# A change to a kernel

A Trainium2 kernel in raw Bass. Each change is traced through the code before it is run; then its result is given, and at the end why.

## The inputs

From the reference program:

~~~python
kernel_name = 'mk_xattn_seq_d4_seqx_r8_687a22'
~~~

The reference program's inputs, by name, type and shape:

~~~text
x: float32 [4, 256, 256]
ctx_2048: float32 [4, 64, 256]
mask_BxS2_ik0: int32 [4, 64]
mask_BxS2_bf1: bool [4, 64]
L0_xattn_q_w: float32 [256, 256]
L0_xattn_q_b: float32 [256]
L0_xattn_kv_w: float32 [256, 512]
L0_xattn_kv_b: float32 [512]
L0_xattn_out_w: float32 [256, 256]
L0_xattn_out_b: float32 [256]
L0_xattn_postnorm_w: float32 [256]
L0_xattn_mlp_w1: float32 [256, 1024]
L0_xattn_mlp_b1: float32 [1024]
L0_xattn_mlp_w2: float32 [1024, 256]
L0_xattn_mlp_b2: float32 [256]
L1_xattn_ln1_scale: float32 [256]
L1_xattn_ln1_offset: float32 [256]
L1_xattn_wq1: float32 [256, 2048]
L1_xattn_bq1: float32 [2048]
L1_xattn_wk1: float32 [256, 2048]
L1_xattn_bk1: float32 [2048]
L1_xattn_wv1: float32 [256, 2048]
L1_xattn_bv1: float32 [2048]
L1_xattn_wo1: float32 [2048, 256]
L1_xattn_bo1: float32 [256]
L1_xattn_bias_k1: float32 [1, 1, 16, 128]
L1_xattn_bias_v1: float32 [1, 1, 16, 128]
L1_xattn_ln2_scale: float32 [256]
L1_xattn_ln2_offset: float32 [256]
L1_xattn_wq2: float32 [256, 2048]
L1_xattn_bq2: float32 [2048]
L1_xattn_wk2: float32 [256, 2048]
L1_xattn_bk2: float32 [2048]
L1_xattn_wv2: float32 [256, 2048]
L1_xattn_bv2: float32 [2048]
L1_xattn_wo2: float32 [2048, 256]
L1_xattn_bo2: float32 [256]
L1_xattn_bias_k2: float32 [1, 1, 16, 128]
L1_xattn_bias_v2: float32 [1, 1, 16, 128]
L1_xattn_ln_mlp_scale: float32 [256]
L1_xattn_ln_mlp_offset: float32 [256]
L1_xattn_w_fc1: float32 [256, 1024]
L1_xattn_b_fc1: float32 [1024]
L1_xattn_w_fc2: float32 [1024, 256]
L1_xattn_b_fc2: float32 [256]
L2_xattn_ln1_w: float32 [256]
L2_xattn_ln1_b: float32 [256]
L2_xattn_q_w: float32 [256, 256]
L2_xattn_q_b: float32 [256]
L2_xattn_k_w: float32 [256, 256]
L2_xattn_k_b: float32 [256]
L2_xattn_v_w: float32 [256, 256]
L2_xattn_v_b: float32 [256]
L2_xattn_cproj_w: float32 [256, 256]
L2_xattn_cproj_b: float32 [256]
L2_xattn_ln2_w: float32 [256]
L2_xattn_ln2_b: float32 [256]
L2_xattn_fc_w: float32 [256, 1024]
L2_xattn_fc_b: float32 [1024]
L2_xattn_proj_w: float32 [1024, 256]
L2_xattn_proj_b: float32 [256]
L3_xattn_ln1_scale: float32 [256]
L3_xattn_ln1_offset: float32 [256]
L3_xattn_wq1: float32 [256, 2048]
L3_xattn_bq1: float32 [2048]
L3_xattn_wk1: float32 [256, 2048]
L3_xattn_bk1: float32 [2048]
L3_xattn_wv1: float32 [256, 2048]
L3_xattn_bv1: float32 [2048]
L3_xattn_wo1: float32 [2048, 256]
L3_xattn_bo1: float32 [256]
L3_xattn_bias_k1: float32 [1, 1, 16, 128]
L3_xattn_bias_v1: float32 [1, 1, 16, 128]
L3_xattn_ln2_scale: float32 [256]
L3_xattn_ln2_offset: float32 [256]
L3_xattn_wq2: float32 [256, 2048]
L3_xattn_bq2: float32 [2048]
L3_xattn_wk2: float32 [256, 2048]
L3_xattn_bk2: float32 [2048]
L3_xattn_wv2: float32 [256, 2048]
L3_xattn_bv2: float32 [2048]
L3_xattn_wo2: float32 [2048, 256]
L3_xattn_bo2: float32 [256]
L3_xattn_bias_k2: float32 [1, 1, 16, 128]
L3_xattn_bias_v2: float32 [1, 1, 16, 128]
L3_xattn_ln_mlp_scale: float32 [256]
L3_xattn_ln_mlp_offset: float32 [256]
L3_xattn_w_fc1: float32 [256, 1024]
L3_xattn_b_fc1: float32 [1024]
L3_xattn_w_fc2: float32 [1024, 256]
L3_xattn_b_fc2: float32 [256]
~~~

## The kernel

This version passes the check below. Parts that the changes do not touch are left out, as marked.

~~~python
import numpy as np
from contextlib import ExitStack
import concourse.bass as bass
from concourse import mybir
F32 = mybir.dt.float32
F32R = mybir.dt.float32r
I32 = mybir.dt.int32
U8 = mybir.dt.uint8
ACT = mybir.ActivationFunctionType
ALU = mybir.AluOpType
AX = mybir.AxisListType
P = 128
D = 256
DH = D // P
B = 4
S = 256
C = 64
TOK = B * S
TILES = TOK // P
H = 16
PAIRS = H // 2
HD = 16
HK = 128
F = 1024
FT = F // P
KEYS0 = S + C
VO = HD + 1
MASKED = -1.0e30
WIDTH = 4 * D
RING = 3
ATTN = [("L1", 1), ("L1", 2), ("L3", 1), ("L3", 2)]
COLS = {}
def _col(name, n):
    COLS[name] = (sum(w for _, w in COLS.values()), n)
# ... lines 35 to 60 left out
NCOLS = sum(w for _, w in COLS.values())
ROWS = ["L0_out_b", "L0_mlp_b2", "L1_b_fc2", "L2_cproj_b", "L2_proj_b", "L3_b_fc2"]
UPDATES = [("L0", TILES), ("M0", B), ("T0", TILES), ("T1", TILES), ("M1", B),
           ("L2", TILES), ("M2", B), ("T2", TILES), ("T3", TILES), ("M3", B)]
def rows_before(phase):
    n = 0
    for name, k in UPDATES:
        if name == phase:
            return n
        n += k
    return n
def norms_before(phase):
    n = 0
    for name, k in UPDATES[1:]:
        if name == phase:
            return n
        n += k
    return n
def build(nc, t):
    ctx = ExitStack()
    with ctx:
        def sb(name, shape, dt=F32):
            return ctx.enter_context(nc.sbuf_tensor(name, shape, dt))
        def sem(name):
            return ctx.enter_context(nc.semaphore(name))
# ... lines 86 to 99 left out
        arena = sb("arena", [P, 16384])
        A = arena[:, 0:8192].rearrange("p (d g r s k) -> p d g r s k", d=DH, g=2, r=PAIRS, s=4)
        VW = arena[:, 8192:16384].rearrange("p (b r n) -> p b r n", b=B, r=PAIRS)
# ... lines 103 to 106 left out
        vw0 = arena[:, 9728:10240].rearrange("p (d n) -> p d n", d=DH)
        ow0 = arena[:, 10240:10752].rearrange("p (d n) -> p d n", d=DH)
        copies_f = arena[:, 10752:11264].rearrange("p (w c n) -> p w c n", w=2, c=2)
        x0 = arena[:, 11264:13312].rearrange("p (t n) -> p t n", t=TILES)
        VC0 = arena[:, 13312:14336].rearrange("p (b r c) -> p b r c", b=B, r=PAIRS)
        prob0 = arena[:, 14336:14336 + 3 * 2 * KEYS0].rearrange("p (k n) -> p k n", k=3)
        HL = sb("HL", [P, DH, 2, KEYS0 + S], F32R)
        copies = sb("copies", [P, 2, 2, P], F32R)
        KQ = sb("KQ", [P, 3, 2, KEYS0], F32R)
        kq_full = sb("kq_full", [P, 2, KEYS0])
        KC = arena[:, 5632:9728].rearrange("p (m b n) -> p m b n", m=4, b=B)
        VC = sb("VC", [P, B, PAIRS, 2, VO])
        ctxD = sb("ctxD", [P, DH, B, 2 * C])
        Ab = sb("Ab", [P, DH, 2, H])
        cb = sb("cb", [2, 2, PAIRS, 4, C], F32R)
        cbb = sb("cbb", [2, 2, H], F32R)
        cb_round = sb("cb_round", [2, B * C + 1], F32R)
        VWb = sb("VWb", [VO, 2, D])
        bvz = sb("bvz", [P, H, VO])
        bo = sb("bo", [1, 4, D])
        ring = sb("ring", [P, RING, WIDTH])
        wp2 = ring[:, 0:2, :]
        vw2 = ring[:, 2, :].rearrange("p (w d n) -> p w d n", w=2, d=DH)
        w1 = sb("w1", [P, DH, F])
        w2 = sb("w2", [P, FT, D])
        KT = sb("KT", [P, 2, B * C + 1])
        split_a = HL[:, :, :, :].rearrange("p m c n -> p (m c n)")
        VT = split_a[:, 0:4 * B * C].rearrange("p (k c n) -> p k c n", k=2, c=2)
        wo = split_a[:, 4 * B * C:4 * B * C + 4 * D].rearrange("p (k c n) -> p k c n", k=2, c=2)
        bvs = KQ[:, :, :, :].rearrange("p k w n -> p (k w n)")[:, 0:2 * H * VO].rearrange("p (c n) -> p c n", c=2)
        z = sb("z", [P, 2, 2, D])
        hT = sb("hT", [P, 2, DH, 2 * P])
        stat = sb("stat", [P, 2, 2, 6])
        mv = sb("mv", [P, 2, 2, 2])
        var = sb("var", [P, 2, 2])
        rstd = sb("rstd", [P, 2, 2])
        neg_half = sb("neg_half", [P, 2])
        sq = sb("sq", [P, D])
        PN = H * C + H + 1
# ... lines 146 to 156 left out
        ps = ctx.enter_context(nc.psum_tensor("ps", [P, 8, 512], F32))
# ... lines 158 to 184 left out
        kq_ready = sem("kq_ready")
        pv0_ps = sem("pv0_ps")
        o0_ready = sem("o0_ready")
        rinv0_ready = sem("rinv0_ready")
        w0_pool = sem("w0_pool")
        t0_ps = sem("t0_ps")
        pt0_ready = sem("pt0_ready")
        kv_ps = sem("kv_ps")
        k_ready = sem("k_ready")
        kb_ready = sem("kb_ready")
        v_ready = sem("v_ready")
        v_rest = sem("v_rest")
        wo_ready = sem("wo_ready")
        wo_rest = sem("wo_rest")
        bv_ready = sem("bv_ready")
        bv_rest = sem("bv_rest")
        a_ps = sem("a_ps")
        a_ready = sem("a_ready")
        vw_ps = sem("vw_ps")
        vw_act = sem("vw_act")
        vw_dve = sem("vw_dve")
        head_used = sem("head_used")
        vwb_ps = sem("vwb_ps")
# ... lines 208 to 235 left out
        zmT_ps = sem("zmT_ps")
        hm_ready = sem("hm_ready")
        f1_ps = sem("f1_ps")
        hid_ready = sem("hid_ready")
        f2_ps = sem("f2_ps")
        dve_step = sem("dve_step")
        def col(name, i=0, n=1):
            at = COLS[name][0] + i
            return cols[:, at:at + n]
        HALF = H // 2 * C
        def jobs():
            out = []
            for b in range(B):
                out.append(("vc", 0, b, 0))
                for g in (2 * b, 2 * b + 1):
                    out.append(("v0", 0, g, 0))
            for m in range(4):
                out.append(("kc", 1, m, 0))
            for b in range(B):
                out.append(("vc", 1, b, 0))
            return out
        JOBS = jobs()
        NJ = len(JOBS)
        NJ0 = NJ - 8
        def job_bank(n):
            return 4 + n if n < 3 else 7 if n < NJ0 else (n - NJ0) % 7
        def act_jobs(n):
            return (n + 1) // 2
        BASE_BANK = (7, 7, 4, 5)
        OUT0 = 2 * PAIRS + 4
        block = ctx.enter_context(nc.Block())
        MLPS = {"M0": ("L0", 0), "M1": ("L1", 1), "M2": ("L2", 2), "M3": ("L3", 3)}
        @block.sync
        def _(sp):
# ... lines 270 to 283 left out
            def load_mlp(l):
                if l > 0:
                    sp.wait_ge(rows_done, rows_before(f"M{l - 1}") + B)
                sp.dma_start(w1[:, :, :], t["w1"][l]).then_inc(in_mlp, 16)
                sp.dma_start(w2[:, :, :], t["w2"][l]).then_inc(in_mlp, 16)
            def load_keys(a):
                if a > 0:
                    sp.wait_ge(vwb_ps, 2 * a - 1)
                sp.dma_start(bvz[:, :, :], t["bvz"][a]).then_inc(in_bv, 16)
                for h in range(H):
                    n = a * H + h
                    if n >= RING:
                        sp.wait_ge(head_used, n - RING + 1)
                    sp.dma_start(ring[:, n % RING, :], t["heads"][a, h]).then_inc(in_ring[n % RING], 16)
            load_mlp(0)
            load_keys(0)
# ... lines 300 to 314 left out
        def _(pool):
# ... lines 316 to 325 left out
            g.memset(prob[:, :, PN - 1:PN], 1.0).then_inc(pool_set, 1)
            pool.wait_ge(pool_set, 10)
            g.affine_select(out=ident[:, :], in_=ident[:, :], compare_op=ALU.not_equal, fill=1.0,
                            base=0, pattern=[[-1, P]], channel_multiplier=1).then_inc(pool_set, 1)
# ... lines 330 to 334 left out
            g.affine_select(out=perm[:, H:VO], in_=perm[:, H:VO], compare_op=ALU.not_equal, fill=1.0,
                            base=-H, pattern=[[-1, 1]], channel_multiplier=1).then_inc(pool_set, 1)
            g.memset(e16[:, HD:VO], 1.0).then_inc(pool_set, 1)
            g.memset(e16q[:, :].rearrange("p (q r) -> p q r", q=4)[:, :, HD:HD + 1], 1.0).then_inc(pool_set, 1)
            g.memset(e48[:, :].rearrange("p (q r) -> p q r", q=2)[:, :, 48:49], 1.0).then_inc(pool_set, 1)
            pool.wait_ge(pool_set, 17)
            g.memset(VC[0:C, :, :, 0, HD:VO], 1.0).then_inc(pool_set, 1)
            pool.wait_ge(pool_set, 18)
            g.memset(VC[C:P, :, :, 1, HD:VO], 1.0).then_inc(pool_set, 1)
            pool.wait_ge(pool_set, 19)
            g.memset(neg_half[:, :], -0.5).then_inc(consts_ready, 1)
            pool.wait_ge(consts_ready, 1)
            def add_row(dst, n, name):
                g.tensor_tensor(dst[:, n, :], x[:, n, :], brow[:, ROWS.index(name), :], ALU.add).then_inc(xb_ready, 1)
            pool.wait_ge(in_vec, 80)
            def keys(a, heads):
                for h in heads:
                    n = a * H + h
                    if n >= 2:
                        pool.wait_ge(a_ps, n - 1)
                    else:
                        pool.wait_ge(in_vec, 80)
                    l, i = ATTN[a]
                    g.tensor_copy(KT[:, n % 2, B * C:B * C + 1], col(f"{l}_bias_k{i}", h)).then_inc(kb_ready, 1)
                    if h == 0:
                        pool.wait_ge(bv_ready, a + 1)
                        g.tensor_tensor(bvs[:, 1, :], bvz[:, :, :].rearrange("p h c -> p (h c)"),
                                        bvs[:, 0, :].bitcast(F32), ALU.subtract).then_inc(bv_rest, 1)
                    pool.wait_ge(wo_ready, n + 1)
                    g.tensor_tensor(wo[:, n % 2, 1, :], ring[:, n % RING, 768:1024], wo[:, n % 2, 0, :].bitcast(F32),
                                    ALU.subtract).then_inc(wo_rest, 1)
            pool.wait_ge(in_w0, 16 * 4)
            for n in range(TILES * PAIRS):
                pool.wait_ge(rinv0_ready, n + 1)
                w = prob0[:, n % 3, :].rearrange("p (e c) -> p e c", e=2)
                g.tensor_tensor(w, w, rinv[:, n % 2, 0:2].unsqueeze(2).broadcast_to([P, 2, KEYS0]), ALU.mult)\
                    .then_inc(w0_pool, 1)
                if n < TILES:
                    add_row(x0, n, "L0_out_b")
            def power(phase, i, width):
                n, k = norms_before(phase) + i, i % 2
                pool.wait_ge(var_ready, n + 1)
                g.tensor_tensor(rstd[:, k, 0:width], var[:, k, 0:width], neg_half[:, 0:width], ALU.pow)\
                    .then_inc(rstd_ready, 1)
            def first_norms(a):
                power(f"T{a}", 0, 1)
                power(f"T{a}", 1, 1)
            def tokens(a):
                for n in range(TILES):
                    k = n % 2
                    if n + 2 < TILES:
                        power(f"T{a}", n + 2, 1)
                    pool.wait_ge(rinv_ready, 8 * a + n + 1)
                    pm = prob[:, k, 0:H // 2 * C].rearrange("p (h c) -> p h c", c=C)
                    g.tensor_tensor(pm, pm, rinv[:, k, 0:H // 2].unsqueeze(2).broadcast_to([P, H // 2, C]), ALU.mult)
                    pb = prob[:, k, H * C:H * C + H]
                    g.tensor_tensor(pb, pb, rinv[:, k, :], ALU.mult).then_inc(p_ready, 1)
            def mlp_rows(l, name):
                power(f"M{l}", 0, 2)
                power(f"M{l}", 1, 2)
                for b in range(B):
                    if 1 <= b < B - 1:
                        power(f"M{l}", b + 1, 2)
                    for n in (2 * b, 2 * b + 1):
                        if l > 0:
                            pool.wait_ge(zm_ready, l * B + b + 1)
                        add_row(x, n, name)
                    if l == 1 and b == 0:
                        pool.wait_ge(rows_done, rows_before("M1"))
                        g.memset(arena[:, 5632:9728], 0.0).then_inc(kc_clear, 1)
            pool.wait_ge(xb_ready, TILES)
            mlp_rows(0, "L0_mlp_b2")
            keys(0, range(2))
# ... lines 408 to 417 left out
            for n in range(TILES):
                if n + 2 < TILES:
                    power("L2", n + 2, 1)
                pool.wait_ge(z_ready, 2 * TILES + n + 1)
                add_row(x, n, "L2_cproj_b")
            mlp_rows(2, "L2_proj_b")
# ... lines 424 to 433 left out
        def _(pe):
            mm = nc.tensor.matmul
            def project(lo, hi):
                for n in range(lo, hi):
# ... lines 438 to 441 left out
                    if kind == "kc":
                        for d in range(DH):
                            mm(o[:, 0:B * C], wp2[:, d, 512 + i * P:512 + (i + 1) * P], ctxT[:, 0, d, :],
                               start=(d == 0), stop=False)
                        mm(o[:, 0:B * C], e16q[:, :], mask[0:1, l, :], start=False, stop=True).then_inc(proj_ps, 1)
                    elif kind == "vc":
                        w = vw0 if l == 0 else vw2[:, 0, :, :]
# ... lines 449 to 456 left out
            def attend0():
                N = TILES * PAIRS
                def pair_of(n):
                    return n // 2, n // 2 // PAIRS, (n // 2) % PAIRS, n % 2
                def base(t):
                    bank = BASE_BANK[t] if t < 4 else 7
                    b, m, w = t // 4, t // 2 % 2, t % 2
                    width = S if w else KEYS0
                    for d in range(DH):
                        last = mm(ps[:, bank, 0:width], w0[:, w, d, m * P:(m + 1) * P], kinT[:, d, b, KEYS0 - width:KEYS0],
                                  start=(d == 0), stop=(d == 1))
                    last.then_inc(base_ps, 1)
# ... lines 469 to 498 left out
                def turn(n):
                    pe.wait_ge(w0_pool, n + 1)
                    if n == 0:
                        pe.wait_ge(base_copied, 4)
                    if n >= 1:
                        pe.wait_ge(pt0_ready, n)
                    for c in range(5):
                        last = nc.tensor.transpose(ps[:, 4 + c // 4, (c % 4) * P:(c % 4 + 1) * P],
                                                   prob0[:, n % 3, c * P:(c + 1) * P], ident[:, :])
                    last.then_inc(t0_ps, 1)
# ... lines 509 to 525 left out
                def output(g):
                    if g == 0:
                        pe.wait_ge(in_w0, 16 * 4)
                    pe.wait_ge(o0_ready, PAIRS * (g // 2 + 1))
                    for d in range(DH):
                        last = mm(ps[:, 7, 256:512], oT0[:, g // 2 % 2, g % 2, d, :], ow0[:, d, :],
                                  start=(d == 0), stop=(d == 1))
                    last.then_inc(o_ps, 1)
                def bank7_read(i):
                    step, b = i % (2 * PAIRS), (i - OUT0) // (2 * PAIRS)
                    if i >= OUT0 and step in (4, 5):
                        pe.wait_ge(rows_done, 2 * b + step - 4 + 1)
                    elif 8 <= step < 12 and i // (2 * PAIRS) + 1 < B:
                        pe.wait_ge(base_copied, 4 * (i // (2 * PAIRS) + 1) + step - 8 + 1)
                    elif 12 <= step < 15 and i // (2 * PAIRS) + 1 < B:
                        n = 3 * (i // (2 * PAIRS) + 1) + step - 12
                        pe.wait_ge(proj_act if n % 2 == 0 else proj_dve, n // 2 + 1)
                    else:
                        pe.wait_ge(kq_ready, i + 5)
# ... lines 545 to 589 left out
                    pe.wait_ge(rows_done, g)
                    output(g)
            def heads_kv(a, h):
                n = a * H + h
                k, w = n % 2, ring[:, n % RING, :]
                pe.wait_ge(in_ring[n % RING], 16 * (n // RING + 1))
                if h >= 2:
                    pe.wait_ge(k_ready, n - 1)
                    pe.wait_ge(v_ready, n - 1)
                    pe.wait_ge(v_rest, n - 1)
                for d in range(DH):
                    mm(ps[:, k, 0:B * C], w[:, d * P:(d + 1) * P], ctxT[:, 0, d, :], start=(d == 0), stop=(d == 1))
                for d in range(DH):
                    last = mm(ps[:, k, 256:512], w[:, 256 + d * P:256 + (d + 1) * P], ctxT[:, h % 2, d, :],
                              start=(d == 0), stop=(d == 1))
                last.then_inc(kv_ps, 1)
            def turn_z(tile, n, bank=7):
                k = tile % 2
                pe.wait_ge(z_ready, n + 1)
                if n >= 1:
                    pe.wait_ge(h_ready, n)
                for d in range(DH):
                    last = nc.tensor.transpose(ps[:, bank, d * P:(d + 1) * P], z[:, k, 0, d * P:(d + 1) * P], ident[:, :])
                last.then_inc(zT_ps, 1)
            def keys(a, seq):
                l, i = ATTN[a]
                def products(h):
                    n = a * H + h
                    k, w = n % 2, ring[:, n % RING, :]
                    pe.wait_ge(k_ready, n + 1)
                    pe.wait_ge(kb_ready, n + 1)
                    if n >= 1:
                        pe.wait_ge(a_ready, n)
                    for d in range(DH):
                        mm(ps[:, 2 + d, 0:B * C + 1], w[:, 512 + d * P:512 + (d + 1) * P], KT[:, k, :], start=True, stop=True)
                    mm(ps[0:2, 4, 0:B * C + 1], col(f"{l}_bq{i}", 2 * h, 2), KT[:, k, :], start=True, stop=True).then_inc(a_ps, 1)
                    pe.wait_ge(v_rest, n + 1)
                    pe.wait_ge(wo_rest, n + 1)
                    if h == 0:
                        pe.wait_ge(rows_done, rows_before(f"T{a}"))
                    if n >= 2:
                        pe.wait_ge(vw_act, n - 1)
                        pe.wait_ge(vw_dve, n - 1)
                    for g in range(2):
                        for p, (c, e) in enumerate(((0, 0), (0, 1), (1, 0))):
                            last = mm(ps[:, 5 + k, g * D:(g + 1) * D], VT[:, k, c, g * P:(g + 1) * P], wo[:, k, e, :],
                                      start=(p == 0), stop=(p == 2))
                    last.then_inc(vw_ps, 1)
                    if h == 0:
                        pe.wait_ge(bv_rest, a + 1)
                    for p, (c, e) in enumerate(((0, 0), (0, 1), (1, 0))):
                        last = mm(ps[0:VO, 7, 0:D], bvs[:, c, h * VO:(h + 1) * VO], wo[:, k, e, :],
                                  start=(h == 0 and p == 0), stop=False)
                    last.then_inc(head_used, 1)
                for h in range(H):
                    if h >= 1 and h + 1 < H:
                        heads_kv(a, h + 1)
                    if h == 1:
                        pe.wait_ge(h_ready, seq * TILES + 1)
                    products(h)
                    if h == 0:
                        turn_z(0, seq * TILES, bank=6)
                mm(ps[0:VO, 7, 0:D], e16[:, :], bo[:, a, :], start=False, stop=True).then_inc(vwb_ps, 1)
            def tokens(a, seq):
                base = seq * TILES
                pe.wait_ge(a_ready, H * (a + 1))
                pe.wait_ge(ones_ready, 1)
                def odd_bias_rows():
                    pe.wait_ge(vwb_ready, 2 * a + 1)
                    pe.wait_ge(vw_act, H * (a + 1))
                    pe.wait_ge(vw_dve, H * (a + 1))
                    mm(ps[0:VO, 6, 0:D], perm[:, :], VWb[:, 0, :], start=True, stop=True).then_inc(vwb_ps, 1)
                def scores(g):
                    n, k, b = base + g, g % 2, g // 2
# ... lines 664 to 680 left out
                    for d in range(DH):
                        mm(ps[:, 2, 0:H], hT[:, k, d, 0:P], Ab[:, d, b % 2, :], start=(d == 0), stop=False)
                    mm(ps[:, 2, 0:H], ones_r[:, :], cbb[:, b % 2, :], start=False, stop=True).then_inc(s_ps, 1)
                def turn_p(g):
                    n, k = base + g, g % 2
                    pe.wait_ge(p_ready, 8 * a + g + 1)
                    pe.wait_ge(p_half, 8 * a + g + 1)
                    if n >= 1:
                        pe.wait_ge(pT_act, n)
                    if 8 * a + g >= 1:
                        pe.wait_ge(pT_dve, 8 * a + g)
                    for c in range(PAIRS):
                        nc.tensor.transpose(ps[:, 3 + c // 4, (c % 4) * P:(c % 4 + 1) * P],
                                            prob[:, k, c * P:(c + 1) * P], ident[:, :])
                    nc.tensor.transpose(ps[0:VO, 5, 0:P], prob[:, k, H * C:PN], ident[:, :]).then_inc(pT_ps, 1)
                def output(g):
                    n, k, b = base + g, g % 2, g // 2
                    pe.wait_ge(pT_act, n + 1)
                    pe.wait_ge(pT_dve, 8 * a + g + 1)
                    if g == 0:
                        pe.wait_ge(vwb_ready, 2 * a + 2)
                    if g >= 1:
                        pe.wait_ge(rows_done, rows_before(f"T{a}") + g)
                    for c in range(PAIRS):
                        mm(ps[:, 6, 0:D], pT[:, k, c, :], VW[:, b, c, :], start=(c == 0), stop=False)
                    mm(ps[:, 6, 0:D], pT[0:VO, k, 8, :], VWb[:, b % 2, :], start=False, stop=True).then_inc(o_ps, 1)
                for i in range(TILES + 1):
                    if i < TILES:
# ... lines 709 to 728 left out
                def queries(g):
                    pe.wait_ge(h_ready, base + g + 1)
                    if g >= 1:
                        pe.wait_ge(q_ready, g)
                    for m in range(4):
                        for d in range(DH):
                            last = mm(ps[:, 4, m * P:(m + 1) * P], wp2[:, d, m * P:(m + 1) * P], hT[:, g % 2, d, 0:P],
                                      start=(d == 0), stop=(d == 1))
                    last.then_inc(q_ps, 1)
                def scores(g):
                    k, b = g % 2, g // 2
                    pe.wait_ge(q_ready, g + 1)
                    for m in range(4):
                        last = mm(ps[:, m, 0:4 * C], qT2[:, k, m, :], KC[:, m, b, :], start=True, stop=True)
                    last.then_inc(s_ps, 1)
                def turn_p(g):
                    n, k = base + g, g % 2
                    pe.wait_ge(e_ready, n + 1)
                    pe.wait_ge(pT_act, n)
                    for c in range(PAIRS):
                        last = nc.tensor.transpose(ps[:, 5 + c // 4, (c % 4) * P:(c % 4 + 1) * P],
                                                   prob[:, k, c * P:(c + 1) * P], ident[:, :])
                    last.then_inc(pT_ps, 1)
                def values(g):
                    n, k, b = base + g, g % 2, g // 2
                    pe.wait_ge(pT_act, n + 1)
                    for r in range(PAIRS):
                        at = 256 + r % 4 * 2 * VO
                        last = mm(ps[:, r // 4, at:at + 2 * VO], pT[:, k, r, :],
                                  VC[:, b, r, :, :].rearrange("p e c -> p (e c)"), start=True, stop=True)
                    last.then_inc(pv_ps, 1)
                def output(g):
                    pe.wait_ge(oT_ready, g + 1)
                    for d in range(DH):
                        last = mm(ps[:, 3, 256:512], oT[:, g % 2, d, :], vw2[:, 1, d, :], start=(d == 0), stop=(d == 1))
                    last.then_inc(o_ps, 1)
# ... lines 765 to 806 left out
                def turn(b):
                    k = b % 2
                    pe.wait_ge(zm_ready, base + b + 1)
                    if b >= 1:
                        pe.wait_ge(hm_ready, base + b)
                    for d in range(DH):
                        for u in range(2):
                            last = nc.tensor.transpose(ps[:, 4, d * 256 + u * P:d * 256 + (u + 1) * P],
                                                       z[:, k, u, d * P:(d + 1) * P], ident[:, :])
                    last.then_inc(zmT_ps, 1)
                def up(b):
                    k = b % 2
                    pe.wait_ge(hm_ready, base + b + 1)
                    for f in range(FT):
                        if b >= 1 and f % 2 == 0:
                            pe.wait_ge(hid_ready, (base + b - 1) * FT + f + 2)
                        for d in range(DH):
                            last = mm(ps[:, f // 2, (f % 2) * 256:(f % 2 + 1) * 256], w1[:, d, f * P:(f + 1) * P],
                                      hT[:, k, d, :], start=(d == 0), stop=(d == 1))
                        last.then_inc(f1_ps, 1)
                        if f == FT // 2 - 1 and b + 1 < B:
                            turn(b + 1)
                def down(b):
                    k = b % 2
                    pe.wait_ge(hid_ready, (base + b + 1) * FT)
                    if b >= 1:
                        pe.wait_ge(rows_done, rows_before(f"M{l}") + b)
                    for u in range(2):
                        for f in range(FT):
                            last = mm(ps[:, 5 + u, 0:D], hid[:, k, f, u * P:(u + 1) * P], w2[:, f, :],
                                      start=(f == 0), stop=(f == FT - 1))
                    last.then_inc(f2_ps, 1)
# ... lines 839 to 885 left out
        def _(act):
            a_ = nc.scalar.activation
            def copy(out, in_, bias):
                if bias is None:
                    return a_(out, in_, ACT.Copy)
                return a_(out, in_, ACT.Identity, bias=bias)
            act.wait_ge(in_vec, 80)
            def base0(t):
                m, w = t // 2 % 2, t % 2
                width = S if w else KEYS0
                act.wait_ge(base_ps, t + 1)
                if t >= 2:
                    act.wait_ge(hl_ready, t - 1)
                bank = BASE_BANK[t] if t < 4 else 7
                a_(kq_full[:, t % 2, 0:width], ps[:, bank, 0:width], ACT.Identity,
                   bias=col("L0_q_b" if w else "L0_k_b", m)).then_inc(base_copied, 1)
            def spread0(n):
                pair, w = n // 2, n % 2
                width = S if w else KEYS0
                act.wait_ge(kq_ps, n + 1)
                if pair >= 3:
                    act.wait_ge(s0_ps, 2 * (pair - 3) + 2)
                a_(KQ[:, pair % 3, w, 0:width], ps[:, 7, 0:width], ACT.Identity,
                   bias=col("row48") if w else col("zero")).then_inc(kq_ready, 1)
            def exp0(n):
                act.wait_ge(nb_ready, n + 1)
                if n >= 2:
                    act.wait_ge(rinv0_ready, n - 1)
                if n >= 3:
                    act.wait_ge(t0_ps, n - 2)
                for e in range(2):
                    j = 2 * (n % 2) + e
                    last = a_(prob0[:, n % 3, e * KEYS0:(e + 1) * KEYS0], ps[:, j, 0:KEYS0], ACT.Exp,
                              bias=nb[:, n % 2, 1, e:e + 1], scale=1.0 / HD, accum_out=sm[:, n % 2, e:e + 1])
                last.then_inc(p0_ready, 1)
            def values0(pair):
                b, rr, m = pair // PAIRS, pair % 4, pair // 4 % 2
                at = slice(32 * rr, 32 * rr + 32)
                act.wait_ge(pv0_ps, 2 * pair + 2)
                if b >= 2:
                    act.wait_ge(o_ps, 2 * (b - 1))
                c = COLS["L0_v_b"][0] + m
                a_(oT0[at, b % 2, :, m, :], ps[at, 6, 0:2 * P].rearrange("p (u n) -> p u n", u=2), ACT.Identity,
                   bias=cols[at, c:c + 1]).then_inc(o0_ready, 1)
            def turned_o(n, bias, at):
                k = n % 2
                act.wait_ge(oT_ps, n + 1)
                for d in range(DH):
                    last = a_(oT[:, k, d, :], ps[:, 7, at + d * P:at + (d + 1) * P], ACT.Identity, bias=col(bias, d))
                last.then_inc(oT_ready, 1)
            N = TILES * PAIRS
            def job0(n):
                act.wait_ge(proj_ps, n + 1)
                job_out(act, copy, n).then_inc(proj_act, 1)
# ... lines 940 to 961 left out
            def scaled(n, scale, offset, bank=7):
                k = n % 2
                act.wait_ge(zT_ps, n + 1)
                for d in range(DH):
                    last = a_(hT[:, k, d, 0:P], ps[:, bank, d * P:(d + 1) * P], ACT.Identity,
                              scale=col(scale, d), bias=col(offset, d))
                last.then_inc(h_ready, 1)
            def mlp(l, scale, offset, bias, gelu):
                base = l * B
                def turned(b):
                    k = b % 2
                    act.wait_ge(zmT_ps, base + b + 1)
                    for d in range(DH):
                        last = a_(hT[:, k, d, :], ps[:, 4, d * 256:(d + 1) * 256], ACT.Identity,
                                  scale=col(scale, d), bias=col(offset, d))
                    last.then_inc(hm_ready, 1)
                turned(0)
                for b in range(B):
                    if b >= 2:
                        act.wait_ge(f2_ps, base + b - 1)
                    for f in range(FT):
                        if f % 2 == 0:
                            act.wait_ge(f1_ps, (base + b) * FT + f + 2)
                        a_(hid[:, b % 2, f, :], ps[:, f // 2, (f % 2) * 256:(f % 2 + 1) * 256], gelu,
                           bias=col(bias, f)).then_inc(hid_ready, 1)
                        if f == FT // 2 - 1 and b + 1 < B:
                            turned(b + 1)
            def keys(a, seq):
                l, i = ATTN[a]
                act.wait_ge(in_bv, 16 * (a + 1))
                if a > 0:
                    act.wait_ge(head_used, a * H)
                a_(bvs[:, 0, :], bvz[:, :, :].rearrange("p h c -> p (h c)"), ACT.Copy).then_inc(bv_ready, 1)
                for step in range(H + 1):
                    n = a * H + step
                    k = n % 2
                    if step < H:
                        act.wait_ge(kv_ps, n + 1)
                        if n >= 2:
                            act.wait_ge(a_ps, n - 1)
                        a_(KT[:, k, 0:B * C], ps[:, k, 0:B * C], ACT.Identity, bias=col(f"{l}_bk{i}", step))\
                            .then_inc(k_ready, 1)
                        if n >= 2:
                            act.wait_ge(vw_ps, n - 1)
                        a_(VT[:, k, 0, :], ps[:, k, 256:512], ACT.Identity, bias=col(f"{l}_bv{i}", step))\
                            .then_inc(v_ready, 1)
                        if n >= 2:
                            act.wait_ge(head_used, n - 1)
                        a_(wo[:, k, 0, :], ring[:, n % RING, 768:1024], ACT.Copy).then_inc(wo_ready, 1)
                    if step >= 1:
                        n, h = n - 1, step - 1
                        act.wait_ge(vw_ps, n + 1)
                        a_(VW[C:P, 1 - h % 2:B:2, h // 2, :], ps[C:P, 5 + n % 2, :].rearrange("p (g n) -> p g n", g=2),
                           ACT.Copy).then_inc(vw_act, 1)
                    if step == 1:
                        scaled(seq * TILES, f"{l}_ln{i}_scale", f"{l}_ln{i}_offset", bank=6)
            def tokens(a, seq):
                base = seq * TILES
                l, i = ATTN[a]
                for g in range(TILES + 1):
                    if g >= 1:
                        n, k = base + g - 1, (g - 1) % 2
                        act.wait_ge(pT_ps, n + 1)
                        a_(pT[:, k, 0:4, :], ps[:, 3, :].rearrange("p (c n) -> p c n", c=4), ACT.Copy).then_inc(pT_act, 1)
                    if g + 1 < TILES:
                        scaled(base + g + 1, f"{l}_ln{i}_scale", f"{l}_ln{i}_offset")
                    if g < TILES:
                        n, k = base + g, g % 2
                        act.wait_ge(sub_half, 8 * a + g + 1)
                        a_(prob[:, k, 0:HALF], prob[:, k, 0:HALF], ACT.Exp, scale=float(HK) ** -0.5).then_inc(e_half, 1)
                        act.wait_ge(s_used, n + 1)
                        a_(prob[:, k, HALF:H * C + H], prob[:, k, HALF:H * C + H], ACT.Exp, scale=float(HK) ** -0.5)\
# ... lines 1034 to 1075 left out
        def _(dve):
            v = nc.vector
            steps = [0]
            def link(ins):
                steps[0] += 1
                ins.then_inc(dve_step, 1)
                dve.wait_ge(dve_step, steps[0])
            def copy(out, in_, bias):
                if bias is None:
                    return v.tensor_copy(out, in_)
                return v.tensor_scalar(out, in_, bias, None, ALU.add)
# ... lines 1087 to 1092 left out
            def split0(t):
                b, m, w = t // 4, t // 2 % 2, t % 2
                width = S if w else KEYS0
                at = slice(KEYS0, KEYS0 + S) if w else slice(0, KEYS0)
                dve.wait_ge(base_copied, t + 1)
                if b >= 1:
                    dve.wait_ge(kq_ps, 2 * (PAIRS * (b - 1) + 4 * m + 3) + w + 1)
                full = kq_full[:, t % 2, 0:width]
                v.tensor_copy(HL[:, m, 0, at], full).then_inc(hl_step, 1)
                dve.wait_ge(hl_step, t + 1)
                v.tensor_tensor(HL[:, m, 1, at], full, HL[:, m, 0, at].bitcast(F32), ALU.subtract).then_inc(hl_ready, 1)
            def job0(n):
                dve.wait_ge(proj_ps, n + 1)
                job_out(dve, copy, n).then_inc(proj_dve, 1)
# ... lines 1107 to 1111 left out
            def max0(n):
                dve.wait_ge(s0_ps, n + 1)
                if n >= 2:
                    dve.wait_ge(p0_ready, n - 1)
                j = 2 * (n % 2)
                link(v.tensor_reduce(nb[:, n % 2, 0, :], ps[:, j:j + 2, 0:KEYS0], AX.X, ALU.max))
                v.tensor_scalar(nb[:, n % 2, 1, :], nb[:, n % 2, 0, :], -1.0 / HD, None, ALU.mult).then_inc(nb_ready, 1)
            def copy0(n):
                dve.wait_ge(t0_ps, n + 1)
                if n >= 2:
                    dve.wait_ge(pv0_ps, n - 1)
                v.tensor_copy(pT[:, n % 2, 0:5, :].rearrange("p c n -> p (c n)"),
                              ps[:, 4:6, :].rearrange("p q n -> p (q n)")[:, 0:5 * P]).then_inc(pt0_ready, 1)
            def invert0(n):
                k = n % 2
                dve.wait_ge(p0_ready, n + 1)
                if n >= 2:
                    dve.wait_ge(w0_pool, n - 1)
                v.reciprocal(rinv[:, k, 0:2], sm[:, k, 0:2]).then_inc(rinv0_ready, 1)
            def rows0(g):
                dve.wait_ge(o_ps, g + 1)
                dve.wait_ge(xb_ready, g + 1)
                v.tensor_tensor(x0[:, g, :], ps[:, 7, 256:512], x0[:, g, :], ALU.add).then_inc(rows_done, 1)
            N = TILES * PAIRS
            for i in range(N + 4):
# ... lines 1137 to 1151 left out
            def spread(src, k, u, rms):
                if rms:
                    link(v.tensor_tensor_reduce(sq[:, :], src, src, 1.0 / D, 0.0, ALU.mult, ALU.add, mv[:, k, u, 1:2]))
                else:
                    link(v.bn_stats(stat[:, k, u, :], src))
                    link(v.bn_aggr(mv[:, k, u, :], stat[:, k, u, :]))
                return v.tensor_scalar(var[:, k, u:u + 1], mv[:, k, u, 1:2], 1e-6 if rms else 1e-5, None, ALU.add)
            def normalise(dst, src, k, u, rms):
                if rms:
                    return v.tensor_scalar(dst, src, rstd[:, k, u:u + 1], None, ALU.mult)
                return v.tensor_scalar(dst, src, mv[:, k, u, 0:1], rstd[:, k, u:u + 1], ALU.subtract, ALU.mult)
            def mlp_spread(l, b):
                src, rms = (x0, True) if l == 0 else (x, False)
                for u in range(2):
                    last = spread(src[:, 2 * b + u, :], b % 2, u, rms)
                last.then_inc(var_ready, 1)
            def mlp_z(l, b):
                src, rms = (x0, True) if l == 0 else (x, False)
                k = b % 2
                if b >= 2:
                    dve.wait_ge(zmT_ps, l * B + b - 1)
                dve.wait_ge(rstd_ready, norms_before(f"M{l}") + b + 1)
                for u in range(2):
                    last = normalise(z[:, k, u, :], src[:, 2 * b + u, :], k, u, rms)
                last.then_inc(zm_ready, 1)
# ... lines 1177 to 1193 left out
            def first_z2():
                tile_spread(0)
                tile_spread(1)
                for g in range(2):
                    tile_z("L2", 2 * TILES + g, g)
                    tile_spread(g + 2)
            CBP = COLS["cb_parts"][0]
            def keys(a, seq):
                dve.wait_ge(rows_done, rows_before(f"T{a}"))
                tile_spread(0)
                tile_spread(1)
                l, i = ATTN[a]
                def values_rest(h):
                    n = a * H + h
                    dve.wait_ge(v_ready, n + 1)
                    v.scalar_tensor_tensor(VT[:, n % 2, 1, :], ps[:, n % 2, 256:512], col(f"{l}_bv{i}", h),
                                           VT[:, n % 2, 0, :].bitcast(F32), ALU.add, ALU.subtract).then_inc(v_rest, 1)
                values_rest(0)
                tile_z(f"T{a}", seq * TILES, 0)
                for h in range(H):
                    n = a * H + h
                    k, par = n % 2, h % 2
                    if h + 1 < H:
                        values_rest(h + 1)
                    dve.wait_ge(a_ps, n + 1)
                    slots = slice(0, 4, 3) if par == 0 else slice(1, 3)
                    for d in range(DH):
# ... lines 1221 to 1224 left out
                    def parts(dst, lo, hi, fold):
                        return v.scalar_tensor_tensor(dst, fold(ps[0:2, 4, lo:hi]), cols[0:2, CBP:CBP + 1],
                                                      fold(cb_round[:, lo:hi].bitcast(F32)), ALU.mult, ALU.add)
# ... lines 1228 to 1238 left out
                dve.wait_ge(vwb_ps, 2 * a + 1)
                v.tensor_copy(VWb[:, 0, :], ps[0:VO, 7, 0:D]).then_inc(vwb_ready, 1)
            def tile_spread(g):
                spread(x[:, g, :], g % 2, 0, False).then_inc(var_ready, 1)
            def tile_z(phase, n, g):
                k = g % 2
                if n >= 2:
                    dve.wait_ge(zT_ps, n - 1)
                dve.wait_ge(rstd_ready, norms_before(phase) + g + 1)
                normalise(z[:, k, 0, :], x[:, g, :], k, 0, False).then_inc(z_ready, 1)
            def tokens(a, seq):
                base = seq * TILES
                for g in range(TILES + 1):
# ... lines 1252 to 1263 left out
                    if g >= 1:
                        dve.wait_ge(pT_ps, n)
                        v.tensor_copy(pT[:, 1 - k, 4:8, :], ps[:, 4, :].rearrange("p (c n) -> p c n", c=4))
                        v.tensor_copy(pT[0:VO, 1 - k, 8, :], ps[0:VO, 5, 0:P]).then_inc(pT_dve, 1)
                    if g == TILES and a % 2 == 1:
                        mlp_z(a, 0)
                    if g < TILES:
# ... lines 1271 to 1273 left out
                        def of(stats, half):
                            return stats[:, k, half * H // 2:(half + 1) * H // 2].unsqueeze(2)\
                                .broadcast_to([P, H // 2, C])
                        dve.wait_ge(s_ps, n + 1)
                        link(v.tensor_reduce(mx[:, k, H // 2:H], main[1], AX.X, ALU.max))
                        link(v.tensor_tensor(mx2[:, k, :], mx[:, k, :], ps[:, 2, 0:H], ALU.max))
                        v.tensor_tensor(pm[0], main[0], of(mx2, 0), ALU.subtract).then_inc(sub_half, 1)
                        v.tensor_tensor(pm[1], main[1], of(mx2, 1), ALU.subtract)
                        v.tensor_tensor(pb, ps[:, 2, 0:H], mx2[:, k, :], ALU.subtract).then_inc(s_used, 1)
                        if g == 0:
                            dve.wait_ge(vwb_ps, 2 * a + 2)
                            v.tensor_copy(VWb[:, 1, :], ps[0:VO, 6, 0:D]).then_inc(vwb_ready, 1)
                        dve.wait_ge(e_half, 8 * a + g + 1)
                        v.tensor_reduce(sm[:, k, 0:H // 2], pm[0], AX.X, ALU.add)
# ... lines 1288 to 1293 left out
                    if g >= 1:
                        dve.wait_ge(o_ps, TILES + base + g)
                        v.tensor_tensor(x[:, g - 1, :], ps[:, 6, 0:D], x[:, g - 1, :], ALU.add).then_inc(rows_done, 1)
            def attend2(seq):
                base = seq * TILES
# ... lines 1299 to 1303 left out
                def queries(g):
                    dve.wait_ge(q_ps, g + 1)
                    v.tensor_tensor(qT2[:, g % 2, :, :], ps[:, 4, :].rearrange("p (m n) -> p m n", m=4),
                                    col("L2_q_b", 0, 4).unsqueeze(2).broadcast_to([P, 4, P]), ALU.add)\
                        .then_inc(q_ready, 1)
                def values(g):
                    k = g % 2
                    dve.wait_ge(pv_ps, g + 1)
                    o = ps[:, 0:2, 256:256 + PAIRS * VO].rearrange("p q (h c) -> p q h c", h=PAIRS)
                    rk = rinv[:, k, :].rearrange("p (q h) -> p q h", q=2)
                    link(v.reciprocal(rk, o[:, :, :, HD]))
                    v.tensor_tensor(on[:, k, :].rearrange("p (q h c) -> p q h c", q=2, h=PAIRS), o[:, :, :, 0:HD],
                                    rk.unsqueeze(3).broadcast_to([P, 2, PAIRS, HD]), ALU.mult).then_inc(on_ready, 1)
                tile_z("L2", base + 2, 2)
                queries(0)
                for i in range(TILES + 3):
# ... lines 1320 to 1336 left out
                    if i >= 3:
                        g = i - 3
                        dve.wait_ge(o_ps, TILES + base + g + 1)
                        dve.wait_ge(xb_ready, TILES * XB_AT["L2"] + g + 1)
                        v.tensor_tensor(x[:, g, :], ps[:, 3, 256:512], x[:, g, :], ALU.add).then_inc(rows_done, 1)
                    if i + 1 < TILES:
                        queries(i + 1)
# ... lines 1344 to 1347 left out
            XB_AT = {"M0": 1, "M1": 2, "L2": 3, "M2": 4, "M3": 5}
# ... lines 1349 to 1366 left out
def _halves(w):
    return np.ascontiguousarray(np.asarray(w).reshape(-1, P, w.shape[-1]).transpose(1, 0, 2))
def _padded(w):
    out = np.zeros((w.shape[0], H, 32), w.dtype)
    out[:, :, :HD] = w.reshape(w.shape[0], H, HD)
    return out.reshape(w.shape[0], H * 32)
def _copies():
    out = np.zeros((4, 2, HD, 2, 2, 2, 4, HD), np.float32)
    for w, blocks in enumerate(("HLH", "HHL")):
        for j, part in enumerate(blocks):
            for e in range(2):
                for c in range(HD):
                    out[:, e, c, w, "HL".index(part), e, j, c] = 1.0
    return out.reshape(P, 2, 2, P)
def _padded_bias(v, row16):
    out = np.zeros((H, 32), v.dtype)
    out[:, :HD] = v.reshape(H, HD)
    out[:, HD] = row16
    return out.reshape(4, P).T
# ... lines 1386 to 1425 left out
        wo = i[f"{l}_wo{k}"].reshape(H, HK, D)
# ... lines 1427 to 1451 left out
def kernel(**inputs):
# ... lines 1453 to 1456 left out
    for name, a in _layout(inputs).items():
        a = np.ascontiguousarray(a)
        arrays[f"in_{name}_dram"] = a
        t[name] = nc.dram_tensor(f"in_{name}_dram", a.shape, mybir.dt.from_np(a.dtype), kind="ExternalInput").ap()
    t["mask_i"] = t["mask_i"].broadcast_to([P, B * C])
    t["brow"] = t["brow"].unsqueeze(0).broadcast_to([P, len(ROWS), D])
    out = nc.dram_tensor("out_0_dram", (B, S, D), F32, kind="ExternalOutput").ap()
# ... lines 1464 to 1468 left out
~~~

## The check

Each version is built for the chip and then run in the instruction-level simulator with its race detector on. The run must end, and the outputs must be finite and agree with the reference within bounds. A version can fail by a data race, a semaphore race, a deadlock, NaN or inf, wrong values, a read of memory that it has not written, or a refusal by the build. The simulator fills memory that was never written with NaN and refuses most reads of bytes that still belong to an earlier tile.

## Change 1, to the kernel above

~~~diff
--- before.py
+++ after.py
@@ -113,7 +113,7 @@
         HL = sb("HL", [P, DH, 2, KEYS0 + S], F32R)
         copies = sb("copies", [P, 2, 2, P], F32R)
         KQ = sb("KQ", [P, 3, 2, KEYS0], F32R)
-        kq_full = sb("kq_full", [P, 2, KEYS0])
+        kq_full = arena[:, 1024:1024 + 2 * KEYS0].rearrange("p (k n) -> p k n", k=2)
         KC = arena[:, 5632:9728].rearrange("p (m b n) -> p m b n", m=4, b=B)
         VC = sb("VC", [P, B, PAIRS, 2, VO])
         ctxD = sb("ctxD", [P, DH, B, 2 * C])
@@ -129,11 +129,14 @@
         vw2 = ring[:, 2, :].rearrange("p (w d n) -> p w d n", w=2, d=DH)
         w1 = sb("w1", [P, DH, F])
         w2 = sb("w2", [P, FT, D])
-        KT = sb("KT", [P, 2, B * C + 1])
+        KW = B * C + 2
         split_a = HL[:, :, :, :].rearrange("p m c n -> p (m c n)")
         VT = split_a[:, 0:4 * B * C].rearrange("p (k c n) -> p k c n", k=2, c=2)
-        wo = split_a[:, 4 * B * C:4 * B * C + 4 * D].rearrange("p (k c n) -> p k c n", k=2, c=2)
-        bvs = KQ[:, :, :, :].rearrange("p k w n -> p (k w n)")[:, 0:2 * H * VO].rearrange("p (c n) -> p c n", c=2)
+        KT = split_a[:, 4 * B * C:4 * B * C + 4 * KW].rearrange("p (k c n) -> p k c n", k=2, c=2)
+        split_b = KQ[:, :, :, :].rearrange("p k w n -> p (k w n)")
+        bvs = split_b[:, 0:2 * H * VO].rearrange("p (c n) -> p c n", c=2)
+        bqs = split_b[:, 2 * H * VO:2 * H * VO + 4 * H].rearrange("p (c n) -> p c n", c=2)
+        ww = sb("ww", [P, 2, 2, 2 * D], F32R)
         z = sb("z", [P, 2, 2, D])
         hT = sb("hT", [P, 2, DH, 2 * P])
         stat = sb("stat", [P, 2, 2, 6])
@@ -191,11 +194,13 @@
         pt0_ready = sem("pt0_ready")
         kv_ps = sem("kv_ps")
         k_ready = sem("k_ready")
+        k_rest = sem("k_rest")
+        kb_round = sem("kb_round")
         kb_ready = sem("kb_ready")
         v_ready = sem("v_ready")
         v_rest = sem("v_rest")
-        wo_ready = sem("wo_ready")
-        wo_rest = sem("wo_rest")
+        ww_ready = sem("ww_ready")
+        ww_rest = sem("ww_rest")
         bv_ready = sem("bv_ready")
         bv_rest = sem("bv_rest")
         a_ps = sem("a_ps")
@@ -242,6 +247,7 @@
         def col(name, i=0, n=1):
             at = COLS[name][0] + i
             return cols[:, at:at + n]
+        PASSES = ((0, 0), (0, 1), (1, 0))
         HALF = H // 2 * C
         def jobs():
             out = []
@@ -355,14 +361,20 @@
                     else:
                         pool.wait_ge(in_vec, 80)
                     l, i = ATTN[a]
-                    g.tensor_copy(KT[:, n % 2, B * C:B * C + 1], col(f"{l}_bias_k{i}", h)).then_inc(kb_ready, 1)
+                    one = slice(B * C, KW)
+                    bias_key = col(f"{l}_bias_k{i}", h).broadcast_to([P, 2])
+                    g.tensor_copy(KT[:, n % 2, 0, one], bias_key).then_inc(kb_round, 1)
+                    pool.wait_ge(kb_round, n + 1)
+                    g.tensor_tensor(KT[:, n % 2, 1, one], bias_key, KT[:, n % 2, 0, one].bitcast(F32), ALU.subtract)\
+                        .then_inc(kb_ready, 1)
                     if h == 0:
                         pool.wait_ge(bv_ready, a + 1)
+                        g.tensor_tensor(bqs[:, 1, :], col(f"{l}_bq{i}", 0, 2 * H), bqs[:, 0, :].bitcast(F32), ALU.subtract)
                         g.tensor_tensor(bvs[:, 1, :], bvz[:, :, :].rearrange("p h c -> p (h c)"),
                                         bvs[:, 0, :].bitcast(F32), ALU.subtract).then_inc(bv_rest, 1)
-                    pool.wait_ge(wo_ready, n + 1)
-                    g.tensor_tensor(wo[:, n % 2, 1, :], ring[:, n % RING, 768:1024], wo[:, n % 2, 0, :].bitcast(F32),
-                                    ALU.subtract).then_inc(wo_rest, 1)
+                    pool.wait_ge(ww_ready, n + 1)
+                    g.tensor_tensor(ww[:, n % 2, 1, :], ring[:, n % RING, 512:1024], ww[:, n % 2, 0, :].bitcast(F32),
+                                    ALU.subtract).then_inc(ww_rest, 1)
             pool.wait_ge(in_w0, 16 * 4)
             for n in range(TILES * PAIRS):
                 pool.wait_ge(rinv0_ready, n + 1)
@@ -596,6 +608,7 @@
                 if h >= 2:
                     pe.wait_ge(k_ready, n - 1)
                     pe.wait_ge(v_ready, n - 1)
+                    pe.wait_ge(k_rest, n - 1)
                     pe.wait_ge(v_rest, n - 1)
                 for d in range(DH):
                     mm(ps[:, k, 0:B * C], w[:, d * P:(d + 1) * P], ctxT[:, 0, d, :], start=(d == 0), stop=(d == 1))
@@ -616,29 +629,34 @@
                 def products(h):
                     n = a * H + h
                     k, w = n % 2, ring[:, n % RING, :]
-                    pe.wait_ge(k_ready, n + 1)
+                    pe.wait_ge(k_rest, n + 1)
                     pe.wait_ge(kb_ready, n + 1)
+                    pe.wait_ge(ww_rest, n + 1)
+                    if h == 0:
+                        pe.wait_ge(bv_rest, a + 1)
                     if n >= 1:
                         pe.wait_ge(a_ready, n)
                     for d in range(DH):
-                        mm(ps[:, 2 + d, 0:B * C + 1], w[:, 512 + d * P:512 + (d + 1) * P], KT[:, k, :], start=True, stop=True)
-                    mm(ps[0:2, 4, 0:B * C + 1], col(f"{l}_bq{i}", 2 * h, 2), KT[:, k, :], start=True, stop=True).then_inc(a_ps, 1)
+                        for p, (c, e) in enumerate(PASSES):
+                            mm(ps[:, 2 + d, 0:KW], ww[:, k, c, d * P:(d + 1) * P], KT[:, k, e, :],
+                               start=(p == 0), stop=(p == 2))
+                    for p, (c, e) in enumerate(PASSES):
+                        last = mm(ps[0:2, 4, 0:KW], bqs[:, c, 2 * h:2 * h + 2], KT[:, k, e, :],
+                                  start=(p == 0), stop=(p == 2))
+                    last.then_inc(a_ps, 1)
                     pe.wait_ge(v_rest, n + 1)
-                    pe.wait_ge(wo_rest, n + 1)
                     if h == 0:
                         pe.wait_ge(rows_done, rows_before(f"T{a}"))
                     if n >= 2:
                         pe.wait_ge(vw_act, n - 1)
                         pe.wait_ge(vw_dve, n - 1)
                     for g in range(2):
-                        for p, (c, e) in enumerate(((0, 0), (0, 1), (1, 0))):
-                            last = mm(ps[:, 5 + k, g * D:(g + 1) * D], VT[:, k, c, g * P:(g + 1) * P], wo[:, k, e, :],
+                        for p, (c, e) in enumerate(PASSES):
+                            last = mm(ps[:, 5 + k, g * D:(g + 1) * D], VT[:, k, c, g * P:(g + 1) * P], ww[:, k, e, D:2 * D],
                                       start=(p == 0), stop=(p == 2))
                     last.then_inc(vw_ps, 1)
-                    if h == 0:
-                        pe.wait_ge(bv_rest, a + 1)
-                    for p, (c, e) in enumerate(((0, 0), (0, 1), (1, 0))):
-                        last = mm(ps[0:VO, 7, 0:D], bvs[:, c, h * VO:(h + 1) * VO], wo[:, k, e, :],
+                    for p, (c, e) in enumerate(PASSES):
+                        last = mm(ps[0:VO, 7, 0:D], bvs[:, c, h * VO:(h + 1) * VO], ww[:, k, e, D:2 * D],
                                   start=(h == 0 and p == 0), stop=False)
                     last.then_inc(head_used, 1)
                 for h in range(H):
@@ -991,6 +1009,7 @@
                 act.wait_ge(in_bv, 16 * (a + 1))
                 if a > 0:
                     act.wait_ge(head_used, a * H)
+                a_(bqs[:, 0, :], col(f"{l}_bq{i}", 0, 2 * H), ACT.Copy)
                 a_(bvs[:, 0, :], bvz[:, :, :].rearrange("p h c -> p (h c)"), ACT.Copy).then_inc(bv_ready, 1)
                 for step in range(H + 1):
                     n = a * H + step
@@ -999,7 +1018,7 @@
                         act.wait_ge(kv_ps, n + 1)
                         if n >= 2:
                             act.wait_ge(a_ps, n - 1)
-                        a_(KT[:, k, 0:B * C], ps[:, k, 0:B * C], ACT.Identity, bias=col(f"{l}_bk{i}", step))\
+                        a_(KT[:, k, 0, 0:B * C], ps[:, k, 0:B * C], ACT.Identity, bias=col(f"{l}_bk{i}", step))\
                             .then_inc(k_ready, 1)
                         if n >= 2:
                             act.wait_ge(vw_ps, n - 1)
@@ -1007,7 +1026,7 @@
                             .then_inc(v_ready, 1)
                         if n >= 2:
                             act.wait_ge(head_used, n - 1)
-                        a_(wo[:, k, 0, :], ring[:, n % RING, 768:1024], ACT.Copy).then_inc(wo_ready, 1)
+                        a_(ww[:, k, 0, :], ring[:, n % RING, 512:1024], ACT.Copy).then_inc(ww_ready, 1)
                     if step >= 1:
                         n, h = n - 1, step - 1
                         act.wait_ge(vw_ps, n + 1)
@@ -1205,6 +1224,9 @@
                 l, i = ATTN[a]
                 def values_rest(h):
                     n = a * H + h
+                    dve.wait_ge(k_ready, n + 1)
+                    v.scalar_tensor_tensor(KT[:, n % 2, 1, 0:B * C], ps[:, n % 2, 0:B * C], col(f"{l}_bk{i}", h),
+                                           KT[:, n % 2, 0, 0:B * C].bitcast(F32), ALU.add, ALU.subtract).then_inc(k_rest, 1)
                     dve.wait_ge(v_ready, n + 1)
                     v.scalar_tensor_tensor(VT[:, n % 2, 1, :], ps[:, n % 2, 256:512], col(f"{l}_bv{i}", h),
                                            VT[:, n % 2, 0, :].bitcast(F32), ALU.add, ALU.subtract).then_inc(v_rest, 1)
~~~

### Trace

1. Hunks in order.
- `kq_full` moves from its own tensor to `arena[:, 1024:1664]`.
- `KT` moves into `split_a` as [P, 2, 2, 258] F32R. `bqs` is new in `split_b`. `ww` [P, 2, 2, 512] F32R replaces `wo`.
- Semaphores: `k_rest`, `kb_round`, `ww_ready`, `ww_rest` are added; `wo_ready` and `wo_rest` go.
- `PASSES` is a shared constant.
- Pool `keys`: two bias columns of `KT` as high and low parts, `bqs[:, 1]`, `ww[:, k, 1]`.
- PE `heads_kv`: one more wait, on `k_rest`.
- PE `products`: three passes into banks 2, 3 and 4, with waits moved forward.
- ACT `keys`: `bqs[:, 0]`, `KT[:, k, 0]`, `ww[:, k, 0]`.
- DVE `values_rest`: a new read of `ps[:, n % 2, 0:B * C]` and a write of `KT[:, k, 1]`.

2. Shapes. HL holds 2·2·576 = 2304 columns. VT takes 0:1024 and KT takes 1024:1024+4·258 = 2056, so it fits. KQ holds 3·2·320 = 1920; bvs takes 0:544 and bqs takes 544:608, giving 32 columns per part. `col(bq, 0, 2 * H)` is also 32 wide. KW = 258 fits a 512-column bank. Per partition, `ww` adds 8192 B, while old KT (2056 B) and `kq_full` (2560 B) leave: +3576 B. The total cannot be formed because several allocations are left out.

3. Does `kq_full` at 1024:1664 meet other arena data? A covers 0:8192, but its use belongs to the attention phases after layer 0. The last `kq_full` reader is DVE `split0`, and the printed key phase begins on DVE behind `dve.wait_ge(rows_done, rows_before(f"T{a}"))`. KC starts at 5632 and the other printed layer-0 views start at 9728. The arena views in lines 103 to 106 are left out, so nothing is claimed about them.

4. May KT be written while PE still reads HL for layer 0? The earliest new writer is Pool, in `keys(0, range(2))`. It comes after `mlp_rows(0, ...)`, whose `power("M0", 3, 2)` waits for DVE statistics of rows 6 and 7. Those rows need `dve.wait_ge(o_ps, g + 1)` for g = 7, and the PE output matmul for g = 7 follows the attention matmuls. The skill page on TensorE says matmuls start and complete in program order. ACT's write of `KT[:, k, 0, 0:B*C]` sits behind the same `kv_ps` wait as VT, already in HL. This closes for Pool and ACT.

5. Pool's two bias writes, n = 0: `tensor_copy` into part 0 raises `kb_round` to 1, then `pool.wait_ge(kb_round, n + 1)` precedes the subtract. At n = 2, `pool.wait_ge(a_ps, n - 1)` asks for 1, so head 0's matmuls on KT slot 0 are over. At n = 63 it asks for 62. Columns 256:258 are disjoint from the 0:256 that ACT and DVE write. Both columns are filled before `kb_ready`, so the 258-wide read finds no unwritten element.

6. `bqs`. ACT writes part 0 without an increment, and the next ACT instruction raises `bv_ready`; ACT is strict FIFO. Pool waits `bv_ready >= a + 1`, writes `bqs[:, 1]`, then increments `bv_rest` on the following instruction, whose per-core work comes after. PE waits `bv_rest >= a + 1` before head 0's products. For a = 1, ACT rewrites `bqs` after `head_used >= 16`, which follows all PE reads and, through `bv_rest`, Pool's read. Closed.

7. `ww`, n = 2, slot 0: ACT waits `head_used >= 1`, which PE raises after the last read of `ww[:, 0]` for head 0. Pool's reading of head 0 was before `ww_rest`, which PE awaited. Pool writes part 1 after `ww_ready >= 3`; PE waits `ww_rest >= 3`. The ring slot is reloaded after `head_used >= n - RING + 1`, later than both copies of 512:1024. Closed.

8. Do the earlier waits make a cycle? At head 0 PE needs `k_rest 1`, `kb_ready 1`, `ww_rest 1` and `bv_rest 1`. ACT supplies `bv_ready`, and after `kv_ps 1` also `k_ready`, `v_ready`, `ww_ready`. DVE runs `values_rest(0)` before `tile_z`. Pool's n = 0 and n = 1 need no `a_ps`. At a middle head 8, DVE calls `values_rest(8)` in iteration 7, before its wait for `a_ps >= 8`, so `k_rest 9` does not depend on products(8). ACT's step 8 waits only for heads 6 and older before giving `ww_ready 9`. No printed cycle.

9. DVE's new write of `KT[:, k, 1, 0:256]`: `k_ready >= n + 1` implies ACT passed `a_ps >= n - 1`, so head n−2's PE reads are over. PE reads after `k_rest >= n + 1`. `heads_kv` for h ≥ 2 waits `k_rest >= n - 1` before bank k is overwritten. The buffer side closes.

10. Does that instruction's PSUM read share a bank with another engine? PE puts K in `ps[:, k, 0:256]` and V in `ps[:, k, 256:512]`; one bank has 512 fp32, so both halves are bank k. ACT order for head n: read the K half, increment `k_ready`, then read the V half with `a_(VT[:, k, 0, :], ps[:, k, 256:512], ...)`, increment `v_ready`. Before the change, DVE's only read of this bank followed `dve.wait_ge(v_ready, n + 1)`, after both ACT reads. Now `dve.wait_ge(k_ready, n + 1)` releases DVE's read of `ps[:, n % 2, 0:B * C]` exactly when ACT may start on the V half.

11. Is there some other order between the two? With n = 0, ACT has no wait between K and V. DVE's read waits on `k_ready 1`, never on `v_ready 1`, and ACT's V read waits on nothing from DVE. With n = 5, bank 1: ACT's extra wait is `vw_ps >= 4`, about head 3, and it needs nothing DVE does for head 5. With n = 63, bank 1: `vw_ps >= 62`, the same. Both reads cover all 128 partitions, hence all four quadrants. The pair is unordered at each of these heads.

12. Is a read against a read harmless? The Trainium skill's PSUM page says otherwise: ScalarE and VectorE reads overlapping in one bank and quadrant raise `PSUM_COLLISION` even with disjoint columns, and can return wrong data. The printed passing code keeps these engines apart: banks 3 and 4 in `turn_p`, and ACT's `ps[C:P, 5 + n % 2, :]` on the upper partitions. That the detector treats read pairs this way is inferred.

13. Remaining places. Banks 2 to 4 are rewritten after `a_ready >= n`. Each of their regions opens with p = 0 and closes with p = 2 before the next group starts, so no accumulation group is broken. Pass pairs (0,0), (0,1), (1,0) give high·high, high·low and low·high, matching the existing scheme, so values stay accurate.

14. Weighing: shapes, split arithmetic, buffer reuse and waits hold in the printed lines. The hidden arena views and the total space remain open. The fault that stands is DVE's K read and ACT's V read in one PSUM bank, first reachable, and unordered, at head 0 of the first attention. The forecast is a data race in the form of a PSUM bank conflict; the remaining chance of passing is that the checker ignores two reads.

Verdict before the run: it fails with a data race (chance of passing: 27 in 100).

### Result

The version failed with a data race.

~~~text
PsumBankConflict: PSUM bank conflict (core 0): DVE READ(ps) and the earlier Activation READ(ps) both use PSUM bank 0, partitions 0-31, and nothing orders them: the earlier instruction is Activation instruction #296 and engine DVE is only synchronized with Activation instructions through #295.
Prior Instruction I-7979 : ACT Activation out=[dt.float32r@HL_set:[[2304, 128], [1, 256]]] in=[dt.float32@ps_set+256:[[4096, 128], [1, 256]], dt.float32@cols_set+48:[[407, 128], [1, 1]], 1, 0] func=ActivationFunctionType.Identity  update:S[v_ready]++1
Current Instruction I-10035 : DVE TensorScalarPtr wait:S[k_ready]>=1 out=[dt.float32r@HL_set+1282:[[2304, 128], [1, 256]]] in=[dt.float32@ps_set:[[4096, 128], [1, 256]], dt.float32@cols_set+32:[[407, 128], [1, 1]], dt.float32@HL_set+1024:[[2304, 128], [1, 256]]] op0=AluOpType.add reverse0=False op1=AluOpType.subtract reverse1=False apply_transpose=False is_tensor_scalar_addr=False is_scalar_tensor_tensor=True is_tensor_tensor_scan=False negate_second_output=False  update:S[k_rest]++1
~~~

## Trying a fix

Steps 10 and 11 found this fault: DVE I-10035, released by `k_ready >= 1`, reads bank 0 beside ACT I-7979, the V read that raises `v_ready`. A repair can put DVE's K read behind `v_ready >= n + 1`; no other printed place has the slip.

~~~diff
--- before.py
+++ after.py
@@ -1225,8 +1225,7 @@
                 def values_rest(h):
                     n = a * H + h
-                    dve.wait_ge(k_ready, n + 1)
+                    dve.wait_ge(v_ready, n + 1)
                     v.scalar_tensor_tensor(KT[:, n % 2, 1, 0:B * C], ps[:, n % 2, 0:B * C], col(f"{l}_bk{i}", h),
                                            KT[:, n % 2, 0, 0:B * C].bitcast(F32), ALU.add, ALU.subtract).then_inc(k_rest, 1)
-                    dve.wait_ge(v_ready, n + 1)
                     v.scalar_tensor_tensor(VT[:, n % 2, 1, :], ps[:, n % 2, 256:512], col(f"{l}_bv{i}", h),
                                            VT[:, n % 2, 0, :].bitcast(F32), ALU.add, ALU.subtract).then_inc(v_rest, 1)
~~~

ACT raises `v_ready` after both its reads of bank k and after writing `KT[:, k, 0]`, so one wait orders both DVE operations. No new cycle arises: for head n ACT needs at most `vw_ps >= n - 1`, and DVE already took this wait in the same call. PE still waits for `k_rest` and `v_rest` before reusing the bank. The remaining risk is a second fault in left-out lines, such as arena views or the DVE copies from banks 2 to 4. Chance of passing: 80 in 100.

The patched version passed the check.

The run confirms that the moved wait orders the pair and that the build and check pass; the patched version was not run on a chip. The patch cures the fault and keeps all of the change's arithmetic. DVE's K-rest operation can no longer run beside ACT's V read. ACT also needs `kv_ps >= n + 1` for head n, but PE raises that without head n's `k_rest`, so no cycle follows.

## Why change 1 failed

The deciding rule is that reads by two engines of one PSUM bank on the same 32-partition quadrant must be ordered even when their columns are disjoint. The message applies it, and the Trainium skill's PSUM page states it per bank and quadrant. Before the change DVE's only read there already followed `v_ready`.

A run on a chip could go wrong too: by that page, overlapping ScalarE and VectorE reads raise `PSUM_COLLISION`, status 1004, and can return wrong data. How often they overlap here was not run.

The trace in hindsight. Steps 10 and 11 decided it, and for head 0, which the message reports, they hold. Step 12 marked as inferred that the detector treats two reads as a conflict; the message settles this. The doubts of steps 2 and 3, the space total and the left-out arena views under `kq_full`, are settled for the checker by the patched version, which keeps both. Step 4 rests in part on the left-out PE calls around `heads_kv`; the patched version keeps the placement of `KT` and passed. Step 8 says that ACT's step 8 waits only for heads 6 and older, which is false: it also waits for `kv_ps >= 9`, head 8's own projections. PE issues those before `products(7)`, so the step's finding of no cycle stands.

To carry over. When a change adds a VectorE read of a PSUM bank that ScalarE reads in several pieces, check that it is ordered, by a wait on one side or the other, against every ScalarE read of that bank in the same quadrant, not just the piece whose columns match.
